# A change to a kernel

A Trainium2 kernel in Tile for eight cores. Each change is traced through the code before it is run; then its result is given, and at the end why.

## The inputs

From the reference program:

~~~python
kernel_name = 'mk_seq_preln_d1_jaxref_r8_d4a0fb'
~~~

The reference program's inputs, by name, type and shape, before any split over the cores:

~~~text
L0_attn_x: bfloat16 [2, 1024, 128]
L0_attn_Wq: bfloat16 [512, 128]
L0_attn_Wk: bfloat16 [512, 128]
L0_attn_Wv: bfloat16 [1024, 128]
L0_attn_Wg: bfloat16 [1024, 128]
L0_attn_Wo: bfloat16 [128, 1024]
L0_attn_gn_weight: bfloat16 [1024]
L0_attn_gn_bias: bfloat16 [1024]
L0_ffn_centroids: bfloat16 [8, 128]
L0_ffn_ln_g: bfloat16 [8, 128]
L0_ffn_ln_b: bfloat16 [8, 128]
L0_ffn_W1: bfloat16 [8, 128, 512]
L0_ffn_b1: bfloat16 [8, 512]
L0_ffn_W2: bfloat16 [8, 512, 128]
L0_ffn_b2: bfloat16 [8, 128]
~~~

## The kernel

This version passes the check below. Lines that stand in the diff are not repeated here, as marked.

~~~python
import numpy as np
import ml_dtypes
import concourse.bass as bass
import concourse.tile as tile
from concourse import mybir
from concourse.kernels.custom_comms.operand import get_peer_info
from concourse.libnrt import PhysicalAddress, ArmIdentity
BF = mybir.dt.bfloat16
F32 = mybir.dt.float32
ALU = mybir.AluOpType
ACT = mybir.ActivationFunctionType
AX = mybir.AxisListType
GROUPS = [list(range(8))]
EPS = 1e-5
NH, HD, VD, TL = 8, 64, 128, 256
def input_shard_spec():
    return {"L0_attn_x": ("core_a", ("core_b", "hbm"), None)}
def _consts():
    bf = ml_dtypes.bfloat16
    ident = np.eye(128, dtype=np.float32)
    cen = ident - 1.0 / 128
# ... lines 22 to 27 stand in the diff
    for r in range(8):
        for c in range(2):
            t = 256 * (r % 4) + c * 128 + s
            ang = t[:, None] * inv[None, :]
            for qk in range(2):
                g = gam[None, :] ** (t[:, None] * (1.0 if qk else -1.0))
                if qk:
                    g = g * HD**-0.5
# ... lines 36 to 48 stand in the diff
    sb = es.enter_context(tc.tile_pool(name="sb", bufs=1))
    wk = es.enter_context(tc.tile_pool(name="wk", bufs=3))
    pt = es.enter_context(tc.tile_pool(name="pt", bufs=3, space=bass.MemoryType.PSUM))
    po = es.enter_context(tc.tile_pool(name="po", bufs=4, space=bass.MemoryType.PSUM))
    pp = es.enter_context(tc.tile_pool(name="pp", bufs=1, space=bass.MemoryType.PSUM))
    def psum(shape, dt=F32, name="b"):
# ... lines 55 to 61 stand in the diff
    cb = sb.tile([128, 384], BF, name="cb_s")
    Y.dma_start(out=cb[:], in_=cb_d[:, :])
    ident, cen, mask = cb[:, 0:128], cb[:, 128:256], cb[:, 256:384]
    def wload(key, n, eng):
        w = sb.tile([128, n, 128], BF, name="w_" + key)
        eng.dma_start(out=w[:], in_=ins["L0_attn_" + key].rearrange("(p n) h -> p n h", n=n))
        return w
# ... lines 69 to 102 stand in the diff
    V.memset(rcv[:], 0.0)
    eps = sb.tile([128, 1], F32, name="eps")
    V.memset(eps[:], EPS)
    ones = sb.tile([128, 1], BF, name="ones")
    G.memset(ones[:], 1.0)
    mhalf = sb.tile([128, 2], F32, name="mhalf")
    G.memset(mhalf[:], -0.5)
    iota8 = sb.tile([8, 1], F32, name="iota8")
    G.iota(iota8[:], pattern=[[0, 1]], base=0, channel_multiplier=1, allow_small_or_imprecise_dtypes=True)
    P = pp.tile([128, 512], F32, name="P")
# ... lines 113 to 133 stand in the diff
    def ev_w(p, n, name, eng):
        t = sb.tile([128, n * 128], BF, name=name)
        pv = p[:].rearrange("h (n p) -> h p n", n=n)
# ... lines 137 to 144 stand in the diff
    wvT = sb.tile([128, 1024], BF, name="wvT")
    def tr_v(j):
        p = psum([128, 512])
        for i in range(4):
            T.matmul(p[:, i * 128 : i * 128 + 128], wv_n[:, j * 4 + i, :], cen, start=True, stop=True)
# ... lines 150 to 171 stand in the diff
        b = wk.tile([128, 8, 2, 32], BF, name="rb")
# ... lines 173 to 197 stand in the diff
    def state(dst, c, first):
        for pr in range(4):
            for hp in range(2):
                h = pr * 2 + hp
                T.matmul(
                    dst[64 * hp : 64 * hp + 64, pr, :],
                    kr[c][:, h * 64 : h * 64 + 64],
                    v[c][:, h * 128 : h * 128 + 128],
                    start=(first and pr == 0), stop=True, skip_group_check=True,
                )
# ... lines 208 to 263 stand in the diff
    sg = sb.tile([128, 4, 2, 256], BF, name="sg")
    def gate(j):
        p = psum([128, 2, 256])
# ... lines 267 to 286 stand in the diff
            for hp in range(2):
                T.matmul(
                    sp[c, hp][:, pr, :],
                    kT[64 * hp : 64 * hp + 64, pr, c * 128 : c * 128 + 128],
# ... lines 291 to 297 stand in the diff
        sm[c, hp] = m
    def mask_s(c, hp):
        m0 = sb.tile([128, 4, 128], BF, name=f"sr{c}{hp}")
        S.copy(m0[:], sp[c, hp][:])
# ... lines 302 to 344 stand in the diff
                for j in (j0, j1):
                    h = BANKS[j][i]
                    lo = 64 * (h % 2)
                    if part == 0:
                        T.matmul(
                            oT[j][:, i, :], sinv[lo : lo + 64, h // 2, :], qT[lo : lo + 64, h // 2, :],
                            start=(i == 0), stop=False, skip_group_check=True,
                        )
                    else:
                        T.matmul(
                            oT[j][:, i, 128:256], s0[lo : lo + 64, h // 2, :], qT[lo : lo + 64, h // 2, 128:256],
                            start=False, stop=False, skip_group_check=True,
                        )
    def local(j):
        for i, h in enumerate(BANKS[j]):
            for c in range(2):
                T.matmul(
                    oT[j][:, i, c * 128 : c * 128 + 128],
                    v[c][:, h * 128 : h * 128 + 128],
                    sm[c, h % 2][:, h // 2, :],
                    start=False, stop=True, skip_group_check=True,
                )
    def evac(j):
# ... lines 368 to 373 stand in the diff
                T.matmul(
# ... lines 375 to 494 stand in the diff
        hT = wk.tile([128, 4, 256], BF, name="hT")
        ps2 = []
        for f2 in range(2):
            p = psumo([128, 2, 256])
            ps2.append(p)
# ... lines 500 to 579 stand in the diff
    if not _BY_LOGICAL:
        for k in range(128):
            a = ArmIdentity(k, n=128)
            _BY_LOGICAL[a.logical] = a.pa
    return _BY_LOGICAL[logical]
~~~

## The check

Each version is built for the chip and then run in the instruction-level simulator with its race detector on. The run must end, and the outputs must be finite and agree with the reference within bounds. A version can fail by a data race, a semaphore race, a deadlock, NaN or inf, wrong values, a read of memory that it has not written, or a refusal by the build. The simulator fills memory that was never written with NaN and refuses most reads of bytes that still belong to an earlier tile. Tile gives a tile its slot at its first write; tiles of one tag take their slots in the order in which the code first writes them, while other ready work may be reordered; a deadlock over slots is found when the kernel is built.

## Change 1, to the kernel above

~~~diff
--- before.py
+++ after.py
@@ -22,6 +22,11 @@
     s = np.arange(128)
     mask = (s[None, :] >= s[:, None]).astype(np.float32)
     cb = np.concatenate([ident, cen, mask], axis=1).astype(bf)
+    perm = np.zeros((128, 2, 2, 128), np.float32)
+    for c in range(2):
+        for t in range(128):
+            perm[t, c, t % 2, 64 * c + t // 2] = 1.0
+    perm = perm.reshape(128, 512).astype(bf)
     gam = 1.0 - np.exp2(-5.0 - np.arange(NH))
     inv = 1.0 / 10000.0 ** (np.arange(0, HD, 2) / HD)
     tab = np.zeros((8, 128, 2, 2, 2, NH, 32), np.float64)
@@ -36,13 +41,14 @@
                 tab[r, :, qk, c, 0] = g[:, :, None] * np.cos(ang)[:, None, :]
                 tab[r, :, qk, c, 1] = g[:, :, None] * np.sin(ang)[:, None, :]
     tab = tab.reshape(8, 128, 2, 1024).astype(np.float32).astype(bf)
-    return cb, tab
+    return cb, tab, perm
 def kernel(tc, ins, outs):
     nc = tc.nc
     V, S, G, T, Y = nc.vector, nc.scalar, nc.gpsimd, nc.tensor, nc.sync
-    cb_np, tab_np = _consts()
+    cb_np, tab_np, perm_np = _consts()
     cb_d = nc.inline_tensor(cb_np, name="cb")
     tab_d = nc.inline_tensor(tab_np, name="tab")
+    perm_d = nc.inline_tensor(perm_np, name="perm")
     out = outs[0]
     from contextlib import ExitStack
     es = ExitStack()
@@ -55,7 +61,7 @@
         return pt.tile(shape, dt, name=name, tag="b")
     def psumo(shape, dt=F32, name="o"):
         return po.tile(shape, dt, name=name, tag="o")
-    order = es.enter_context(tc.manual_schedule())
+    es.enter_context(tc.manual_schedule())
     S.preload_act_table(ACT.Silu)
     x = sb.tile([128, 2, 128], BF, name="x")
     Y.dma_start(out=x[:], in_=ins["L0_attn_x"][0].rearrange("(c p) h -> p c h", p=128))
@@ -69,34 +75,34 @@
     wk_n = wload("Wk", 4, Y)
     wv_n = sb.tile([128, 8, 128], BF, name="w_Wv")
     wv_v = ins["L0_attn_Wv"].rearrange("(n p) h -> p n h", p=128)
-    S.dma_start(out=wv_n[:, 0:4], in_=wv_v[:, 0:4])
+    Y.dma_start(out=wv_n[:, 0:4], in_=wv_v[:, 0:4])
     tab = sb.tile([128, 2, 2, 2, 8, 32], BF, name="tab_s")
     tabf = tab[:].rearrange("p q c s h f -> p q (c s h f)")
-    pid = Y.partition_id()
-    Y.dma_start(out=tabf[:, 0], in_=tab_d[bass.ds(pid, 1), :, 0, :].rearrange("r p f -> (r p) f"))
-    S.dma_start(out=wv_n[:, 4:8], in_=wv_v[:, 4:8])
+    pid = S.partition_id()
+    S.dma_start(out=tabf[:, 0], in_=tab_d[bass.ds(pid, 1), :, 0, :].rearrange("r p f -> (r p) f"))
+    Y.dma_start(out=wv_n[:, 4:8], in_=wv_v[:, 4:8])
+    wo_n = sb.tile([128, 1024], BF, name="wo_n")
+    Y.dma_start(out=wo_n[:], in_=ins["L0_attn_Wo"][:, :])
     wq_n = wload("Wq", 4, Y)
-    Y.dma_start(out=tabf[:, 1], in_=tab_d[bass.ds(pid, 1), :, 1, :].rearrange("r p f -> (r p) f"))
-    wg_n = wload("Wg", 8, Y)
-    small = sb.tile([8, 5, 128], BF, name="small")
+    S.dma_start(out=tabf[:, 1], in_=tab_d[bass.ds(pid, 1), :, 1, :].rearrange("r p f -> (r p) f"))
+    gw_b = sb.tile([128, 1024], BF, name="gw_b")
+    gb_b = sb.tile([128, 1024], BF, name="gb_b")
+    def bload(t, key):
+        Y.dma_start(out=t[:], in_=ins[key].rearrange("(o c) -> o c", o=1).broadcast_to([128, 1024]))
+    bload(gw_b, "L0_attn_gn_weight")
+    small = sb.tile([8, 3, 128], BF, name="small")
     b1n = sb.tile([8, 512], BF, name="b1n")
     b2n = sb.tile([8, 128], BF, name="b2n")
-    wo_n = sb.tile([128, 1024], BF, name="wo_n")
-    Y.dma_start(out=small[:, 0], in_=ins["L0_attn_gn_weight"].rearrange("(h v) -> h v", h=8))
-    Y.dma_start(out=small[:, 1], in_=ins["L0_attn_gn_bias"].rearrange("(h v) -> h v", h=8))
-    Y.dma_start(out=small[:, 4], in_=ins["L0_ffn_centroids"][:, :])
-    Y.dma_start(out=wo_n[:], in_=ins["L0_attn_Wo"][:, :])
-    Y.dma_start(out=small[:, 2], in_=ins["L0_ffn_ln_g"][:, :])
-    Y.dma_start(out=small[:, 3], in_=ins["L0_ffn_ln_b"][:, :])
+    Y.dma_start(out=small[:, 0], in_=ins["L0_ffn_centroids"][:, :])
+    wg_n = wload("Wg", 8, Y)
+    Y.dma_start(out=small[:, 1], in_=ins["L0_ffn_ln_g"][:, :])
+    Y.dma_start(out=small[:, 2], in_=ins["L0_ffn_ln_b"][:, :])
     Y.dma_start(out=b1n[:], in_=ins["L0_ffn_b1"][:, :])
     Y.dma_start(out=b2n[:], in_=ins["L0_ffn_b2"][:, :])
+    bload(gb_b, "L0_attn_gn_bias")
     w1 = sb.tile([128, 8, 512], BF, name="w1")
     w2 = sb.tile([128, 8, 4, 128], BF, name="w2")
-    for g in range(2):
-        Y.dma_start(out=w1[:, g * 4 : g * 4 + 4], in_=ins["L0_ffn_W1"][g * 4 : g * 4 + 4].rearrange("e d f -> d e f"))
-        Y.dma_start(
-            out=w2[:, g * 4 : g * 4 + 4], in_=ins["L0_ffn_W2"][g * 4 : g * 4 + 4].rearrange("e (p j) d -> p e j d", j=4)
-        )
+    perm = sb.tile([128, 2, 2, 128], BF, name="perm_s")
     warm = sb.tile([128, 512], BF, name="warm")
     V.memset(warm[:], 0.0)
     rcv = sb.tile([128, 3, 512], BF, name="rcv")
@@ -113,21 +119,28 @@
     def spin(n, cols=512):
         for _ in range(n):
             T.matmul(P[:, 0:cols], warm[:, 0:128], warm[:, 0:cols], start=True, stop=True)
-    spin(6)
+    spin(7)
+    cx = ExitStack()
+    cc = cx.enter_context(
+        tc.collective(replica_groups=GROUPS, sems=1, shared_outs=[rcv[:]], alternate_barrier_sems=True)
+    )
     st = sb.tile([128, 2, 6], F32, name="st")
     mv = sb.tile([128, 2, 2], F32, name="mv")
     rs = sb.tile([128, 2], F32, name="rs")
+    xc = sb.tile([128, 2, 128], BF, name="xc")
     xh = sb.tile([128, 2, 128], BF, name="xh")
     for c in range(2):
         V.bn_stats(st[:, c, :], x[:, c, :])
     for c in range(2):
         V.bn_aggr(mv[:, c, :], st[:, c, :])
+    for c in range(2):
+        V.tensor_scalar(xc[:, c, :], x[:, c, :], mv[:, c, 0:1], None, ALU.subtract)
     V.tensor_scalar(rs[:], mv[:, :, 1], EPS, None, ALU.add)
     G.tensor_tensor(rs[:], rs[:], mhalf[:], ALU.pow)
-    for c in range(2):
-        V.tensor_scalar(xh[:, c, :], x[:, c, :], mv[:, c, 0:1], rs[:, c : c + 1], ALU.subtract, ALU.mult)
-    def tr_w(w, n):
-        p = psum([128, n * 128], BF)
+    gat = sb.tile([128, 8, 256], BF, name="gat")
+    G.memset(gat[:], 0.0)
+    def tr_w(w, n, pool):
+        p = pool([128, n * 128], BF)
         for i in range(n):
             T.transpose(p[:, i * 128 : i * 128 + 128], w[:, i, :], ident)
         return p
@@ -137,8 +150,11 @@
         tv = t[:].rearrange("h (p n) -> h p n", n=n)
         (S.copy if eng is S else V.tensor_copy)(tv, pv)
         return t
-    wk_p = tr_w(wk_n, 4)
+    wk_p = tr_w(wk_n, 4, psum)
     wkT = ev_w(wk_p, 4, "wkT", S)
+    xc_p = psumo([128, 256], BF, name="xc_p")
+    for c in range(2):
+        T.transpose(xc_p[:, c * 128 : c * 128 + 128], xc[:, c, :], ident)
     xr_p = psum([128, 256], BF)
     for c in range(2):
         T.transpose(xr_p[:, c * 128 : c * 128 + 128], x[:, c, :], ident)
@@ -150,22 +166,19 @@
         return p
     wv0_p = tr_v(0)
     S.copy(wvT[:, 0:512], wv0_p[:])
-    xT_p = psumo([128, 256], BF, name="xT_p")
-    for c in range(2):
-        T.transpose(xT_p[:, c * 128 : c * 128 + 128], xh[:, c, :], ident)
+    xcT = sb.tile([128, 256], BF, name="xcT")
+    V.tensor_copy(xcT[:], xc_p[:])
     xrT = sb.tile([128, 256], BF, name="xrT")
     V.tensor_copy(xrT[:], xr_p[:])
-    xT = sb.tile([128, 256], BF, name="xT")
-    V.tensor_copy(xT[:], xT_p[:])
-    wv1_p = tr_v(1)
-    V.tensor_copy(wvT[:, 512:1024], wv1_p[:])
+    for c in range(2):
+        V.tensor_scalar(xh[:, c, :], xc[:, c, :], rs[:, c : c + 1], None, ALU.mult)
     def proj(wT, c, pool):
         p = pool([128, 512])
-        T.matmul(p[:], xT[:, c * 128 : c * 128 + 128], wT, start=True, stop=True)
+        T.matmul(p[:], xcT[:, c * 128 : c * 128 + 128], wT, start=True, stop=True)
         return p
-    def raw_of(p, eng=S):
+    def raw_of(p, c):
         raw = wk.tile([128, 8, 2, 32], BF, name="raw")
-        S.copy(raw[:].rearrange("p h t f -> p (h t f)"), p[:])
+        S.activation(raw[:].rearrange("p h t f -> p (h t f)"), p[:], ACT.Copy, scale=rs[:, c : c + 1])
         return raw
     def rot_mul(raw, idx, c):
         a = wk.tile([128, 8, 2, 32], BF, name="ra")
@@ -173,25 +186,35 @@
         V.tensor_mul(a[:], raw[:], tab[:, idx, c, 0].unsqueeze(2).broadcast_to([128, 8, 2, 32]))
         V.tensor_mul(b[:], raw[:], tab[:, idx, c, 1].unsqueeze(2).broadcast_to([128, 8, 2, 32]))
         return a, b
-    def rot_add(ab, nm, engs):
+    def rot_add(ab, nm):
         a, b = ab
         o = sb.tile([128, 8, 2, 32], BF, name=nm)
-        engs[0].tensor_sub(o[:, :, 0, :], a[:, :, 0, :], b[:, :, 1, :])
-        engs[1].tensor_add(o[:, :, 1, :], a[:, :, 1, :], b[:, :, 0, :])
+        V.tensor_sub(o[:, :, 0, :], a[:, :, 0, :], b[:, :, 1, :])
+        V.tensor_add(o[:, :, 1, :], a[:, :, 1, :], b[:, :, 0, :])
         return o[:].rearrange("p h t f -> p (h t f)")
     k_p = [proj(wkT[:], c, psumo) for c in range(2)]
-    kraw = [raw_of(k_p[0]), raw_of(k_p[1])]
+    kraw = [raw_of(k_p[c], c) for c in range(2)]
     v = [sb.tile([128, 1024], BF, name=f"v{c}") for c in range(2)]
-    for c in range(2):
-        for j in range(2):
-            p = proj(wvT[:, j * 512 : j * 512 + 512], c, psum)
-            S.copy(v[c][:, j * 512 : j * 512 + 512], p[:])
-    wq_p = tr_w(wq_n, 4)
+    def vproj(c, j):
+        p = proj(wvT[:, j * 512 : j * 512 + 512], c, psum)
+        S.activation(v[c][:, j * 512 : j * 512 + 512], p[:], ACT.Copy, scale=rs[:, c : c + 1])
+    xh_p = psumo([128, 256], BF, name="xh_p")
+    for c in range(2):
+        T.transpose(xh_p[:, c * 128 : c * 128 + 128], xh[:, c, :], ident)
+    xT = sb.tile([128, 256], BF, name="xT")
+    V.tensor_copy(xT[:], xh_p[:])
+    vproj(0, 0)
+    wv1_p = tr_v(1)
+    vproj(1, 0)
     kr = []
     ab = rot_mul(kraw[0], 0, 0)
-    kr.append(rot_add(ab, "kr0", (V, G)))
+    V.tensor_copy(wvT[:, 512:1024], wv1_p[:])
+    kr.append(rot_add(ab, "kr0"))
     ab = rot_mul(kraw[1], 0, 1)
-    kr.append(rot_add(ab, "kr1", (V, G)))
+    kr.append(rot_add(ab, "kr1"))
+    vproj(0, 1)
+    vproj(1, 1)
+    wq_p = tr_w(wq_n, 4, psumo)
     wqT = ev_w(wq_p, 4, "wqT", V)
     A0 = psumo([128, 4, 128], name="A0")
     A = psumo([128, 4, 128], name="A")
@@ -208,56 +231,75 @@
     def tp(src, c, p):
         for i in range(4):
             T.transpose(p[:, i, c * 128 : c * 128 + 128], src[c][:, i * 128 : i * 128 + 128], ident)
+    kT_p = psum([128, 4, 256], BF)
+    tp(kr, 0, kT_p)
+    tp(kr, 1, kT_p)
     state(A0, 0, True)
     state(A, 0, True)
-    kT_p = psum([128, 4, 256], BF)
-    tp(kr, 0, kT_p)
     state(A, 1, False)
-    tp(kr, 1, kT_p)
     snd = sb.tile([128, 512], BF, name="snd")
     S.copy(snd[:], A[:].rearrange("p a b -> p (a b)"))
+    S.copy(w1[:, 0, 0:1], snd[:, 0:1])
+    kT = sb.tile([128, 4, 256], BF, name="kT")
+    V.tensor_copy(kT[:], kT_p[:])
+    for g in range(2):
+        Y.dma_start(out=w1[:, g * 4 : g * 4 + 4], in_=ins["L0_ffn_W1"][g * 4 : g * 4 + 4].rearrange("e d f -> d e f"))
+    for g in range(2):
+        Y.dma_start(
+            out=w2[:, g * 4 : g * 4 + 4], in_=ins["L0_ffn_W2"][g * 4 : g * 4 + 4].rearrange("e (p j) d -> p e j d", j=4)
+        )
+    Y.dma_start(out=perm[:].rearrange("p c a q -> p (c a q)"), in_=perm_d[:, :])
+    woWn = sb.tile([128, 1024], BF, name="woWn")
+    woBn = sb.tile([128, 1024], BF, name="woBn")
+    RI = sb.tile([128, 136], BF, name="RI")
+    idf = sb.tile([128, 128], F32, name="idf")
+    G.tensor_mul(woWn[:], wo_n[:], gw_b[:])
+    (sem,) = cc.sems
+    for arm in tc.SwitchCoreId([mybir.EngineType.Pool], n=128):
+        me = arm.logical % 8
+        base = arm.logical - me
+        r = me % 4
+        for d in range(3):
+            if r + d + 1 < 4:
+                info = get_peer_info(arm.pa, _pa_of(arm, base + me + d + 1))
+                cc.remote_dma(
+                    rcv[:, d, :], snd[:], remote_sem=sem, pid=info.peer_pid,
+                    routing_id=info.peer_routing_id, dma_engine_mask=info.peer_dma_mask,
+                )
+        if r == 3:
+            cc.wait_entry_barrier(synchronizes=[rcv[:]])
+        n = sum(bin(get_peer_info(_pa_of(arm, base + me - d - 1), arm.pa).peer_dma_mask).count("1") for d in range(r))
+        if n:
+            cc.wait_inc(sem, n, acquire=[rcv[:]])
+    cx.close()
+    cc = cx.enter_context(
+        tc.collective(replica_groups=GROUPS, sems=1, shared_outs=[gat[:]], alternate_barrier_sems=True)
+    )
+    q_p = [proj(wqT[:], c, psumo) for c in range(2)]
+    qraw = [raw_of(q_p[c], c) for c in range(2)]
     s0 = sb.tile([128, 4, 128], BF, name="s0")
     S.copy(s0[:], A0[:])
-    kT = sb.tile([128, 4, 256], BF, name="kT")
-    V.tensor_copy(kT[:], kT_p[:])
-    with tc.collective(replica_groups=GROUPS, sems=1, shared_outs=[rcv[:]], alternate_barrier_sems=True) as cc:
-        (sem,) = cc.sems
-        for arm in tc.SwitchCoreId([mybir.EngineType.Pool], n=128):
-            me = arm.logical % 8
-            base = arm.logical - me
-            r = me % 4
-            for d in range(3):
-                if r + d + 1 < 4:
-                    info = get_peer_info(arm.pa, _pa_of(arm, base + me + d + 1))
-                    cc.remote_dma(
-                        rcv[:, d, :], snd[:], remote_sem=sem, pid=info.peer_pid,
-                        routing_id=info.peer_routing_id, dma_engine_mask=info.peer_dma_mask,
-                    )
-            if r == 3:
-                cc.wait_entry_barrier(synchronizes=[rcv[:]])
-            n = sum(bin(get_peer_info(_pa_of(arm, base + me - d - 1), arm.pa).peer_dma_mask).count("1") for d in range(r))
-            if n:
-                cc.wait_inc(sem, n, acquire=[rcv[:]])
-    gat = sb.tile([128, 8, 256], BF, name="gat")
-    G.memset(gat[:], 0.0)
-    q_p = [proj(wqT[:], c, psumo) for c in range(2)]
-    qraw = [raw_of(q_p[0]), raw_of(q_p[1])]
-    wg_p = tr_w(wg_n, 8)
+    wg_p = tr_w(wg_n, 8, psum)
     wgT = ev_w(wg_p, 8, "wgT", S)
-    vT_p = psum([128, 72], BF)
-    for i in range(5):
+    vT_p = psum([128, 56], BF)
+    for i in range(3):
         T.transpose(vT_p[:, i * 8 : i * 8 + 8], small[:, i, :], ident[0:8, 0:8])
     b1v = b1n[:].rearrange("e (p j) -> e j p", j=4)
-    b1Tv = vT_p[:, 40:72].rearrange("p (j e) -> p j e", j=4)
+    b1Tv = vT_p[:, 24:56].rearrange("p (j e) -> p j e", j=4)
     for j in range(4):
         T.transpose(b1Tv[:, j, :], b1v[:, j, :], ident[0:8, 0:8])
     qr = []
     ab = rot_mul(qraw[0], 1, 0)
-    qr.append(rot_add(ab, "qr0", (V, V)))
+    qr.append(rot_add(ab, "qr0"))
     ab = rot_mul(qraw[1], 1, 1)
-    qr.append(rot_add(ab, "qr1", (V, V)))
-    qT_p = psumo([128, 4, 256], BF, name="qT_p")
-    tp(qr, 0, qT_p)
+    qr.append(rot_add(ab, "qr1"))
+    vT = sb.tile([128, 24], BF, name="vT")
+    V.tensor_copy(vT[:], vT_p[:, 0:24])
+    cent, lnb = vT[:, 0:8], vT[:, 16:24]
+    lng = sb.tile([128, 8], F32, name="lng")
+    V.tensor_copy(lng[:], vT_p[:, 8:16])
+    b1T = sb.tile([128, 32], F32, name="b1T")
+    V.tensor_copy(b1T[:].rearrange("p (e j) -> p e j", j=4), vT_p[:, 24:56].rearrange("p (j e) -> p e j", j=4))
     BANKS = [(0, 2), (1, 3), (4, 6), (5, 7)]
     JO = [0, 2, 1, 3]
     bank_of = {h: (j, i) for j, hs in enumerate(BANKS) for i, h in enumerate(hs)}
@@ -267,20 +309,16 @@
         for i, h in enumerate(BANKS[j]):
             T.matmul(p[:, i, :], wgT[:, h * 128 : h * 128 + 128], xT[:], start=True, stop=True)
         S.activation(sg[:, j], p[:], ACT.Silu)
+    qT_p = psumo([128, 4, 256], BF, name="qT_p")
+    tp(qr, 0, qT_p)
     gate(0)
+    gate(2)
     tp(qr, 1, qT_p)
     qT = sb.tile([128, 4, 256], BF, name="qT")
     V.tensor_copy(qT[:], qT_p[:])
-    vT = sb.tile([128, 40], BF, name="vT")
-    V.tensor_copy(vT[:], vT_p[:, 0:40])
-    gnw, gnb, lnb, cent = vT[:, 0:8], vT[:, 8:16], vT[:, 24:32], vT[:, 32:40]
-    lng = sb.tile([128, 8], F32, name="lng")
-    V.tensor_copy(lng[:], vT_p[:, 16:24])
-    b1T = sb.tile([128, 32], F32, name="b1T")
-    V.tensor_copy(b1T[:].rearrange("p (e j) -> p e j", j=4), vT_p[:, 40:72].rearrange("p (j e) -> p e j", j=4))
     sm = {}
     sp = {}
-    for c in range(2):
+    def scores(c):
         for hp in range(2):
             sp[c, hp] = psumo([128, 4, 128], name="sc")
         for pr in range(4):
@@ -291,7 +329,6 @@
                     qT[64 * hp : 64 * hp + 64, pr, c * 128 : c * 128 + 128],
                     start=True, stop=True,
                 )
-    gate(2)
     def mask_v(c, hp):
         m = sb.tile([128, 4, 128], BF, name=f"sm{c}{hp}")
         V.tensor_mul(m[:], sp[c, hp][:], mask.unsqueeze(1).broadcast_to([128, 4, 128]))
@@ -302,43 +339,44 @@
         m = sb.tile([128, 4, 128], BF, name=f"sm{c}{hp}")
         G.affine_select(m[:], m0[:], pattern=[[0, 4], [1, 128]], compare_op=ALU.is_ge, fill=0.0, base=0, channel_multiplier=-1)
         sm[c, hp] = m
+    G.tensor_copy(RI[:, 0:128], ident)
+    G.tensor_copy(idf[:], ident)
+    scores(0)
+    scores(1)
     mask_v(0, 0)
-    mask_s(1, 0)
+    mask_v(1, 0)
     mask_v(0, 1)
-    mask_v(1, 1)
+    mask_s(1, 1)
     gate(1)
     gate(3)
-    S.preload_act_table(ACT.Sqrt)
+    G.tensor_mul(woBn[:], wo_n[:], gb_b[:])
     sin = sb.tile([128, 512], BF, name="sin")
     V.tensor_add(sin[:], rcv[:, 0, :], rcv[:, 1, :])
     V.tensor_add(sin[:], sin[:], rcv[:, 2, :])
     sinv = sin[:].rearrange("p (a b) -> p a b", a=4)
     cc_p = psum([128, 8])
     T.matmul(cc_p[:], cen, cent, start=True, stop=True)
-    RI = sb.tile([128, 136], BF, name="RI")
     clo = sb.tile([128, 8], BF, name="clo")
-    idf = sb.tile([128, 128], F32, name="idf")
-    G.tensor_copy(RI[:, 0:128], ident)
-    G.tensor_copy(idf[:], ident)
     V.tensor_copy(RI[:, 128:136], cc_p[:])
     V.tensor_sub(clo[:], cc_p[:], RI[:, 128:136])
-    woT_p = psum([128, 8, 128], BF)
-    for h in range(8):
-        T.transpose(woT_p[:, h, :], wo_n[:, h * 128 : h * 128 + 128], ident)
-    wc_p = psum([128, 8, 8])
-    for h in range(8):
-        T.matmul(wc_p[:, h, :], wo_n[:, h * 128 : h * 128 + 128], RI[:, 128:136], start=True, stop=False)
-        T.matmul(wc_p[:, h, :], wo_n[:, h * 128 : h * 128 + 128], clo[:], start=False, stop=True)
-    woW = sb.tile([128, 8, 136], BF, name="woW")
-    woB = sb.tile([128, 8, 136], BF, name="woB")
-    V.tensor_mul(woW[:, :, 0:128], woT_p[:], gnw.unsqueeze(2).broadcast_to([128, 8, 128]))
-    V.tensor_mul(woW[:, :, 128:136], wc_p[:], gnw.unsqueeze(2).broadcast_to([128, 8, 8]))
+    def wo_tr(wn, name, eng):
+        t = sb.tile([128, 8, 136], BF, name=name)
+        p = psum([128, 8, 128], BF)
+        for h in range(8):
+            T.transpose(p[:, h, :], wn[:, h * 128 : h * 128 + 128], ident)
+        pc = psum([128, 8, 8])
+        for h in range(8):
+            T.matmul(pc[:, h, :], wn[:, h * 128 : h * 128 + 128], RI[:, 128:136], start=True, stop=False)
+            T.matmul(pc[:, h, :], wn[:, h * 128 : h * 128 + 128], clo[:], start=False, stop=True)
+        f = S.copy if eng is S else V.tensor_copy
+        f(t[:, :, 0:128], p[:])
+        f(t[:, :, 128:136], pc[:])
+        return t
     oT = {}
     for j in JO:
         oT[j] = psumo([128, 2, 256], name="oT")
     yw = sb.tile([128, 4, 512], BF, name="yw")
     sq = sb.tile([128, 4, 512], BF, name="sq")
-    ss_p = psum([128, 2, 8])
     def cross(j0, j1):
         for i in range(2):
             for part in range(2):
@@ -368,6 +406,31 @@
         of = oT[j][:].rearrange("p a b -> p (a b)")
         S.activation(sq[:, j], of, ACT.Square)
         V.tensor_mul(yw[:, j], of, sg[:, j].rearrange("p a b -> p (a b)"))
+    woW = wo_tr(woWn, "woW", S)
+    S.preload_act_table(ACT.Sqrt)
+    cross(0, 1)
+    cross(2, 3)
+    for j in JO:
+        local(j)
+    evac(0)
+    evac(2)
+    woB = wo_tr(woBn, "woB", V)
+    evac(1)
+    evac(3)
+    Pv = P[:, 0:272].rearrange("p (c n) -> p c n", c=2)
+    for c in range(2):
+        xs = xrT[:, c * 128 : c * 128 + 128]
+        T.matmul(Pv[:, c, :], xs, RI[:], start=(c == 0), stop=False, skip_group_check=True)
+        T.matmul(Pv[:, c, 128:136], xs, clo[:], start=False, stop=False, skip_group_check=True)
+    def gate_bias():
+        for c in range(2):
+            for h in range(8):
+                j, i = bank_of[h]
+                T.matmul(
+                    Pv[:, c, :], sg[:, j, i, c * 128 : c * 128 + 128], woB[:, h, :],
+                    start=False, stop=False, skip_group_check=True,
+                )
+    ss_p = psum([128, 2, 8])
     def sums(j):
         for i in range(2):
             for c in range(2):
@@ -375,120 +438,115 @@
                     ss_p[:, c, j * 2 + i : j * 2 + i + 1], sq[:, j, i * 256 + c * 128 : i * 256 + c * 128 + 128], ones[:],
                     start=True, stop=True,
                 )
-    cross(0, 1)
-    cross(2, 3)
-    for j in JO:
-        local(j)
-    for j in JO[0:2]:
-        evac(j)
-    V.tensor_mul(woB[:, :, 0:128], woT_p[:], gnb.unsqueeze(2).broadcast_to([128, 8, 128]))
-    V.tensor_mul(woB[:, :, 128:136], wc_p[:], gnb.unsqueeze(2).broadcast_to([128, 8, 8]))
-    for j in JO[2:4]:
-        evac(j)
-    Pv = P[:, 0:272].rearrange("p (c n) -> p c n", c=2)
-    for c in range(2):
-        xs = xrT[:, c * 128 : c * 128 + 128]
-        T.matmul(Pv[:, c, :], xs, RI[:], start=(c == 0), stop=False, skip_group_check=True)
-        T.matmul(Pv[:, c, 128:136], xs, clo[:], start=False, stop=False, skip_group_check=True)
-        for h in range(8):
-            j, i = bank_of[h]
-            T.matmul(
-                Pv[:, c, :], sg[:, j, i, c * 128 : c * 128 + 128], woB[:, h, :],
-                start=False, stop=False, skip_group_check=True,
-            )
-    for j in JO:
-        sums(j)
-    rg = sb.tile([128, 2, 8], F32, name="rg")
-    S.activation(rg[:], ss_p[:], ACT.Sqrt, bias=eps[:], scale=1.0 / 128)
-    V.reciprocal(rg[:], rg[:])
     w1g = sb.tile([128, 8, 512], BF, name="w1g")
-    for e in range(8):
+    for e in range(5):
         G.tensor_scalar(w1g[:, e], w1[:, e], lng[:, e : e + 1], None, ALU.mult)
     w1v = w1[:].rearrange("d e (p j) -> d e j p", j=4)
     w1gv = w1g[:].rearrange("d e (p j) -> d e j p", j=4)
     HJ = [(j, i) for j in JO for i in range(2)]
     groups = [(g0, range(g0, min(g0 + 3, 8)), c) for g0 in (0, 3, 6) for c in range(2)]
     ph = {}
-    for g0, ks, c in groups:
-        p = psumo([128, 3, 136], name="ph") if g0 < 6 else psum([128, 3, 136])
-        for k in ks:
-            j, i = HJ[k]
-            T.matmul(
-                p[:, k - g0, :], yw[:, j, i * 256 + c * 128 : i * 256 + c * 128 + 128], woW[:, BANKS[j][i], :],
-                start=True, stop=True,
-            )
-        ph[g0, c] = p
+    def heads(g0):
+        for g, ks, c in groups:
+            if g == g0:
+                p = psumo([128, 3, 136], name="ph") if g0 < 6 else psum([128, 3, 136])
+                for k in ks:
+                    j, i = HJ[k]
+                    T.matmul(
+                        p[:, k - g0, :], yw[:, j, i * 256 + c * 128 : i * 256 + c * 128 + 128], woW[:, BANKS[j][i], :],
+                        start=True, stop=True,
+                    )
+                ph[g0, c] = p
+    heads(0)
+    for j in JO:
+        sums(j)
+    rg = sb.tile([128, 2, 8], F32, name="rg")
+    S.activation(rg[:], ss_p[:], ACT.Sqrt, bias=eps[:], scale=1.0 / 128)
+    V.reciprocal(rg[:], rg[:])
+    heads(3)
+    heads(6)
+    gate_bias()
     us = {}
     rgk = [j * 2 + i for j, i in HJ]
+    rgo = rg[:].rearrange("p c (a b i) -> p c b a i", a=2, b=2)
+    rgs = sb.tile([128, 2, 8], F32, name="rgs")
+    V.tensor_copy(rgs[:].rearrange("p c (b a i) -> p c b a i", a=2, b=2), rgo)
     for g0, ks, c in groups:
         u = sb.tile([128, 3, 136], BF, name=f"u{c}{g0}")
-        for k in ks:
-            sc_ = rg[:, c, rgk[k] : rgk[k] + 1]
-            if c == 0 or g0 == 6:
-                V.tensor_scalar(u[:, k - g0], ph[g0, c][:, k - g0], sc_, None, ALU.mult)
-            else:
-                S.activation(u[:, k - g0], ph[g0, c][:, k - g0], ACT.Copy, scale=sc_)
+        n = len(ks)
+        if c == 0 or g0 == 6:
+            V.tensor_mul(u[:, 0:n], ph[g0, c][:, 0:n], rgs[:, c, g0 : g0 + n].unsqueeze(2).broadcast_to([128, n, 136]))
+        else:
+            for k in ks:
+                S.activation(u[:, k - g0], ph[g0, c][:, k - g0], ACT.Copy, scale=rg[:, c, rgk[k] : rgk[k] + 1])
         us[g0, c] = u
-    for c in range(2):
-        for g0 in (0, 3, 6):
+    for g0 in (0, 3, 6):
+        for c in range(2):
             for k in range(g0, min(g0 + 3, 8)):
                 T.matmul(Pv[:, c, :], ident, us[g0, c][:, k - g0, :], start=False, stop=(k == 7), skip_group_check=True)
-    st2 = sb.tile([128, 2, 6], F32, name="st2")
-    mv2 = sb.tile([128, 2, 2], F32, name="mv2")
-    va = sb.tile([128, 2, 2], F32, name="va")
-    xn = sb.tile([128, 2, 128], BF, name="xn")
-    mx = sb.tile([128, 2, 8], F32, name="mx")
-    ix = sb.tile([128, 2, 8], mybir.dt.uint32, name="ix")
-    ixb = sb.tile([128, 2], BF, name="ixb")
-    for c in range(2):
-        V.bn_stats(st2[:, c, :], Pv[:, c, 0:128])
-    for c in range(2):
-        V.bn_aggr(mv2[:, c, :], st2[:, c, :])
-    V.tensor_scalar(va[:, 1, :], mv2[:, :, 1], 1.0 + EPS, EPS * EPS, ALU.mult, ALU.add)
-    V.tensor_scalar(va[:, 0, :], mv2[:, :, 1], EPS, None, ALU.add)
-    S.activation(va[:], va[:], ACT.Sqrt)
-    for c in range(2):
-        V.max(mx[:, c, :], Pv[:, c, 128:136])
-    for c in range(2):
-        V.max_index(ix[:, c, :], mx[:, c, :], Pv[:, c, 128:136])
-    V.tensor_copy(ixb[:], ix[:, :, 0])
-    V.reciprocal(va[:], va[:])
-    ib_p = psumo([128, 256], BF)
-    for c in range(2):
-        T.transpose(ib_p[:, c * 128 : c * 128 + 128], ixb[:, c : c + 1].broadcast_to([128, 128]), ident)
-    idxB = sb.tile([128, 256], BF, name="idxB")
-    S.copy(idxB[:], ib_p[:])
-    xnT_p = psumo([128, 256], BF)
-    for c in range(2):
-        V.tensor_scalar(xn[:, c, :], Pv[:, c, 0:128], mv2[:, c, 0:1], va[:, 1, c : c + 1], ALU.subtract, ALU.mult)
-        T.transpose(xnT_p[:, c * 128 : c * 128 + 128], xn[:, c, :], ident)
-    xnT = sb.tile([128, 256], BF, name="xnT")
-    V.tensor_copy(xnT[:], xnT_p[:])
-    xm = {}
-    def sel(e, eng):
-        xm[e] = sb.tile([128, 256], BF, name=f"xm{e}")
-        if eng is V:
-            V.scalar_tensor_tensor(xm[e][:], idxB[:], float(e), xnT[:], ALU.is_equal, ALU.mult)
-        else:
-            hit = sb.tile([128, 256], BF, name=f"hit{e}")
-            G.tensor_scalar(hit[:], idxB[:], float(e), None, ALU.is_equal)
-            G.tensor_mul(xm[e][:], hit[:], xnT[:])
-    ohT = sb.tile([8, 256], F32, name="ohT")
-    sel(0, V)
-    sel(1, V)
-    sel(2, V)
-    for e in range(3, 8):
-        sel(e, G)
     b1_p = psum([128, 32])
     for e in range(8):
         for j in range(4):
             T.matmul(b1_p[:, e * 4 + j : e * 4 + j + 1], w1v[:, e, j, :], lnb[:, e : e + 1], start=True, stop=True)
     b1s = sb.tile([128, 32], F32, name="b1s")
+    rb1 = sb.tile([128, 32], BF, name="rb1")
+    st2 = sb.tile([128, 2, 6], F32, name="st2")
+    mv2 = sb.tile([128, 2, 2], F32, name="mv2")
+    va = sb.tile([128, 2, 2], F32, name="va")
+    nb = sb.tile([128, 2], F32, name="nb")
+    xn = sb.tile([128, 2, 128], BF, name="xn")
+    mx = sb.tile([128, 2, 8], F32, name="mx")
+    ix = sb.tile([128, 2, 8], mybir.dt.uint32, name="ix")
+    ixb = sb.tile([128, 2], BF, name="ixb")
+    for c in range(2):
+        V.bn_stats(st2[:, c, :], Pv[:, c, 0:128])
+    for c in range(2):
+        V.bn_aggr(mv2[:, c, :], st2[:, c, :])
+    V.tensor_scalar(va[:, 1, :], mv2[:, :, 1], 1.0 + EPS, EPS * EPS, ALU.mult, ALU.add)
+    V.tensor_scalar(va[:, 0, :], mv2[:, :, 1], EPS, None, ALU.add)
+    S.activation(va[:], va[:], ACT.Sqrt)
+    for c in range(2):
+        V.max(mx[:, c, :], Pv[:, c, 128:136])
+    for c in range(2):
+        V.max_index(ix[:, c, :], mx[:, c, :], Pv[:, c, 128:136])
+    V.reciprocal(va[:], va[:])
+    V.scalar_tensor_tensor(nb[:], mv2[:, :, 0], -1.0, va[:, 1, :], ALU.mult, ALU.mult)
+    V.tensor_copy(ixb[:], ix[:, :, 0])
+    V.tensor_scalar(xn[:, 0, :], Pv[:, 0, 0:128], mv2[:, 0, 0:1], va[:, 1, 0:1], ALU.subtract, ALU.mult)
+    S.activation(xn[:, 1, :], Pv[:, 1, 0:128], ACT.Identity, bias=nb[:, 1:2], scale=va[:, 1, 1:2])
+    ib_p = psumo([128, 256], BF)
+    for c in range(2):
+        T.transpose(ib_p[:, c * 128 : c * 128 + 128], ixb[:, c : c + 1].broadcast_to([128, 128]), ident)
+    xnT_p = psumo([128, 256], BF)
+    for c in range(2):
+        T.transpose(xnT_p[:, c * 128 : c * 128 + 128], xn[:, c, :], ident)
+    idxB = sb.tile([128, 256], BF, name="idxB")
+    V.tensor_copy(idxB[:], ib_p[:])
+    xnT = sb.tile([128, 256], BF, name="xnT")
+    S.copy(xnT[:], xnT_p[:])
+    xm = {}
+    def sel(e, eng, src):
+        xm[e] = sb.tile([128, 256], BF, name=f"xm{e}")
+        if eng is V:
+            V.scalar_tensor_tensor(xm[e][:], idxB[:], float(e), src[:], ALU.is_equal, ALU.mult)
+        else:
+            hit = sb.tile([128, 256], BF, name=f"hit{e}")
+            G.tensor_scalar(hit[:], idxB[:], float(e), None, ALU.is_equal)
+            G.tensor_mul(xm[e][:], hit[:], src[:])
+    ohT = sb.tile([8, 256], F32, name="ohT")
     V.tensor_add(b1s[:], b1_p[:], b1T[:])
-    rb1 = sb.tile([128, 32], BF, name="rb1")
     V.tensor_scalar_max(rb1[:], b1s[:], 0.0)
-    acc = sb.tile([128, 2, 128], F32, name="acc")
-    sc = sb.tile([128, 2, 2], F32, name="scl")
+    sel(0, V, xnT_p)
+    sel(1, V, xnT_p)
+    for e in (5, 6, 7):
+        sel(e, G, xnT)
+    cT_p = psum([128, 8])
+    for e2 in range(8):
+        for j in range(4):
+            T.matmul(
+                cT_p[:, e2 : e2 + 1], w2[:, e2, j, :], rb1[:, e2 * 4 + j : e2 * 4 + j + 1],
+                start=(j == 0), stop=(j == 3),
+            )
     y_p = psum([128, 2, 128], name="y")
     hts = {}
     def up(e):
@@ -500,80 +558,90 @@
             for f in range(2):
                 ft = f2 * 2 + f
                 T.matmul(p[:, f, :], w1gv[:, e, ft, :], xm[e][:], start=True, stop=True)
+        on_v = (1, 3) if e % 4 else (3,)
         for ft in range(4):
             bias = b1s[:, e * 4 + ft : e * 4 + ft + 1]
             p = ps2[ft // 2][:, ft % 2, :]
-            if ft % 2 == 0:
+            if ft in on_v:
+                V.tensor_scalar(hT[:, ft, :], p, bias, 0.0, ALU.add, ALU.max)
+            else:
                 S.activation(hT[:, ft, :], p, ACT.Relu, bias=bias, scale=1.0)
-            else:
-                V.tensor_scalar(hT[:, ft, :], p, bias, 0.0, ALU.add, ALU.max)
         hts[e] = hT
     def down(e):
-        for c in range(2):
+        for a in range(2):
             for ft in range(4):
                 T.matmul(
-                    y_p[:, c, :], hts[e][:, ft, c * 128 : c * 128 + 128], w2[:, e, ft, :],
-                    start=(e == 0 and c == 0 and ft == 0), stop=(e == 7 and ft == 3), skip_group_check=True,
+                    y_p[:, a, :], hts[e][:, ft, a::2], w2[:, e, ft, :],
+                    start=(e == 0 and a == 0 and ft == 0), stop=(e == 7 and ft == 3), skip_group_check=True,
                 )
+    acc = sb.tile([128, 2, 128], F32, name="acc")
+    ahi = sb.tile([128, 2, 128], BF, name="ahi")
+    alo = sb.tile([128, 2, 128], BF, name="alo")
+    sc = sb.tile([128, 2, 2], F32, name="scl")
     up(0)
+    sel(2, V, xnT)
     up(1)
     ct = sb.tile([128, 8], F32, name="ct")
     tot = sb.tile([128, 1], F32, name="tot")
     crow = sb.tile([8, 128], F32, name="crow")
     for e in range(8):
+        if e == 0:
+            V.tensor_reduce(tot[:], cT_p[:], AX.X, ALU.add)
+            V.tensor_scalar(ct[:], cT_p[:], tot[:], None, ALU.subtract)
+            V.tensor_scalar(sc[:, 0, :], va[:, 0, :], 1.0, None, ALU.add)
+            V.tensor_mul(sc[:, 1, :], va[:, 0, :], mv2[:, :, 0])
+        if e in (0, 1):
+            sel(e + 3, V, xnT)
+        if e < 3:
+            V.tensor_scalar(w1g[:, e + 5], w1[:, e + 5], lng[:, e + 5 : e + 6], None, ALU.mult)
         down(e)
         if e + 2 < 8:
             up(e + 2)
-        if e == 0:
-            cT_p = psum([128, 8])
-            for e2 in range(8):
-                for j in range(4):
-                    T.matmul(
-                        cT_p[:, e2 : e2 + 1], w2[:, e2, j, :], rb1[:, e2 * 4 + j : e2 * 4 + j + 1],
-                        start=(j == 0), stop=(j == 3),
-                    )
-            V.tensor_reduce(tot[:], cT_p[:], AX.X, ALU.add)
-            V.tensor_scalar(ct[:], cT_p[:], tot[:], None, ALU.subtract)
+        if e == 1:
             V.tensor_scalar(ohT[:], idxB[0:8, :], iota8[:], None, ALU.is_equal)
         if e == 2:
             cr_p = psum([8, 128])
             T.transpose(cr_p[:], ct[:], idf[:])
             V.tensor_add(crow[:], cr_p[:], b2n[:])
-            V.tensor_scalar(sc[:, 0, :], va[:, 0, :], 1.0, None, ALU.add)
-            V.tensor_mul(sc[:, 1, :], va[:, 0, :], mv2[:, :, 0])
-        if e in (3, 4):
-            c = e - 3
+        if e in (2, 3):
+            c = e - 2
             V.tensor_scalar(
                 acc[:, c, :], Pv[:, c, 0:128], sc[:, 0, c : c + 1], sc[:, 1, c : c + 1], ALU.mult, ALU.subtract
             )
-        if e == 5:
-            for c in range(2):
-                T.matmul(
-                    y_p[:, c, :], ohT[:, c * 128 : c * 128 + 128], crow[:], start=False, stop=False, skip_group_check=True
-                )
+        if e == 4:
+            G.tensor_copy(ahi[:], acc[:])
+            G.tensor_sub(alo[:], acc[:], ahi[:])
+            for a in range(2):
+                T.matmul(y_p[:, a, :], ohT[:, a::2], crow[:], start=False, stop=False, skip_group_check=True)
+        if e == 6:
+            for a in range(2):
+                for c in range(2):
+                    for t in (ahi, alo):
+                        T.matmul(
+                            y_p[:, a, :], perm[:, c, a, :], t[:, c, :], start=False, stop=False, skip_group_check=True
+                        )
     mine = sb.tile([128, 2, 128], BF, name="mine")
-    for c in range(2):
-        V.tensor_add(mine[:, c, :], y_p[:, c, :], acc[:, c, :])
-    with tc.collective(replica_groups=GROUPS, sems=1, shared_outs=[gat[:]], alternate_barrier_sems=True) as cc:
-        (sem,) = cc.sems
-        for arm in tc.SwitchCoreId([mybir.EngineType.Pool], n=128):
-            me = arm.logical % 8
-            base = arm.logical - me
-            info = get_peer_info(arm.pa, _pa_of(arm, base))
-            if me:
-                cc.remote_dma(
-                    gat[:, me, :], mine[:], remote_sem=sem, pid=info.peer_pid,
-                    routing_id=info.peer_routing_id, dma_engine_mask=info.peer_dma_mask,
-                )
-            else:
-                G.tensor_copy(gat[:, 0, :], mine[:].rearrange("p a b -> p (a b)"))
-                cc.wait_entry_barrier(synchronizes=[gat[:]])
-                n = sum(bin(get_peer_info(_pa_of(arm, base + k), arm.pa).peer_dma_mask).count("1") for k in range(1, 8))
-                cc.wait_inc(sem, n, acquire=[gat[:]])
-    ov = out[:, :, :].flatten().rearrange("(r c p h) -> p r c h", r=8, c=2, p=128)
-    gv = gat[:].rearrange("p r (c h) -> p r c h", c=2)
-    Y.dma_start(out=ov[:, 0:4], in_=gv[:, 0:4])
-    S.dma_start(out=ov[:, 4:8], in_=gv[:, 4:8])
+    V.tensor_copy(mine[:, 0, :], y_p[:, 0, :])
+    S.copy(mine[:, 1, :], y_p[:, 1, :])
+    (sem,) = cc.sems
+    for arm in tc.SwitchCoreId([mybir.EngineType.Pool], n=128):
+        me = arm.logical % 8
+        base = arm.logical - me
+        info = get_peer_info(arm.pa, _pa_of(arm, base))
+        if me:
+            cc.remote_dma(
+                gat[:, me, :], mine[:], remote_sem=sem, pid=info.peer_pid,
+                routing_id=info.peer_routing_id, dma_engine_mask=info.peer_dma_mask,
+            )
+        else:
+            G.tensor_copy(gat[:, 0, :], mine[:].rearrange("p a b -> p (a b)"))
+            cc.wait_entry_barrier(synchronizes=[gat[:]])
+            n = sum(bin(get_peer_info(_pa_of(arm, base + k), arm.pa).peer_dma_mask).count("1") for k in range(1, 8))
+            cc.wait_inc(sem, n, acquire=[gat[:]])
+    cx.close()
+    ov = out[:, :, :].flatten().rearrange("(r q f) -> q r f", r=8, q=128)
+    Y.dma_start(out=ov[:, 0:4], in_=gat[:, 0:4])
+    S.dma_start(out=ov[:, 4:8], in_=gat[:, 4:8])
     es.close()
 _BY_LOGICAL = {}
 def _pa_of(arm, logical):
~~~

### Trace

1. The diff in order.
- `_consts`: adds `perm` [128,512].
- Loads: table DMAs move to S, the Wv halves to Y. `gw_b` and `gb_b` arrive broadcast, `small` shrinks to 3 rows, and W1/W2 loads move later.
- Front: the first collective opens early. `xc`, `xcT` are new and `rs` is applied after the projections. `gat` is cleared early.
- Projections: `raw_of` and `vproj` take a scale, and tags "b" and "o" are reordered.
- Middle: `kT_p`, then a one-column write of `w1`; the exchange; the second collective opens through the same `cx`; scores and gates are reordered.
- Wo: `woWn`, `woBn` are scaled before transposition; `wo_tr` is used twice.
- Heads: `rgs`, one multiply per group on V, `gate_bias` later.
- Experts: `sel` sources, `cT_p` earlier, stride-2 token split, `ahi`/`alo` through `perm`.
- Output: a new view of `out`.

2. Tag "b", 3 slots. First writes run: wk_p, xr_p, wv0_p, v00, wv1_p, v10, v01, v11, kT_p, wg_p, vT_p, gate 0, 2, 1, 3, cc_p, woW p, pc, woB p, pc, ss_p, two ph6, b1_p, cT_p, y_p, cr_p. Does any tile need a slot whose reader is issued later? v00 takes wk_p's, read by `ev_w`; wv1_p takes xr_p's, read by the `xrT` copy; v11 takes wv1_p's, read by the `wvT[:, 512:1024]` copy ahead of it. Gate 0 takes kT_p's, and gate 1 takes vT_p's after all three V copies. woB p takes cc_p's; ss_p takes the woW pc slot. b1_p takes ss_p's, read by the Sqrt activation. cT_p and y_p take the ph6 slots, read by the `u` multiplies. cr_p takes b1_p's, read into `b1s`. Every releasing read precedes its successor's first write in the text.

3. Tag "o", 4 slots: xc_p, k0, k1, xh_p, wq_p, A0, A, q0, q1, qT_p, four scores, four oT, ph0 and ph3 pairs, ib_p, xnT_p, then pairs from `up`. qT_p takes A0's slot. `S.copy(s0[:], A0[:])` follows the q reads but precedes `tp(qr, 0, qT_p)`. The fourth score tile takes qT_p's, after `V.tensor_copy(qT[:], qT_p[:])`. oT tiles are first written 0, 1, 2, 3 after all masks. `up(0)` takes the ph3 slots; `up(1)` takes ib_p and xnT_p, whose readers `idxB`, `xnT`, `sel(0, V, xnT_p)`, `sel(1, V, xnT_p)` are all earlier. With `P` that is 3+4+1 = 8 banks, so no slot cycle appears.

4. Cross-engine order. Pool waits in the exchange before `idf`, the mask and `woBn`; its send needs `snd`, which depends on kr and v only, and nothing those need sits behind the wait. `rs` (pow), the memsets and `woWn` precede it. Each core's send to higher ranks comes ahead of its own `wait_inc`, so ranks form a chain of sends that do not depend on receives.

5. Collectives. Is a remote write possible before a local clear? `V.memset(rcv[:], 0.0)` precedes the first entry with `shared_outs=[rcv[:]]`, and `G.memset(gat[:], 0.0)` precedes the second entry. The second opens after `cx.close()`, so the lifetimes follow one another as before. Rank 3 and core 0 still call `wait_entry_barrier`. The counts still sum engine masks over 1 to 3 or 7 senders. `cx` is empty after closing and can accept a new context. The local copy touches `gat[:, 0]`, senders touch rows 1 to 7.

6. The write `S.copy(w1[:, 0, 0:1], snd[:, 0:1])` looks like corruption. The DMA `w1[:, 0:4]` that follows covers that column, and the overlap is a WAW dependence that Tile tracks. It delays the load, and later readers see W1.

7. Scaling. For token t, k = rs[t]·(xc[t]·Wk). In `proj` the output partition is the token, so `scale=rs[:, c : c + 1]` is per token: correct for k, q and v. The gate has tokens on the free axis and uses `xT`, built from `xh`, which already carries rs. All three readers of `xcT` go through a scaled activation.

8. Wo. `wo_n` is [out, (h v)], and the weight runs along (h v); the broadcast row multiplies each column. After transposition row v of head h carries gw[h,v], as the old `gnw.unsqueeze(2)` did. The logits columns come from the scaled slice times RI and clo, matching the old product up to bf16 rounding placement. RI[:,0:128] is written by Pool and 128:136 by V before the Pv matmuls.

9. rgs. HJ has j = 0, 2, 1, 3. With j = 2a+b, the (b, a) order gives 0, 2, 1, 3, so `rgs[:, c, k]` belongs to the head at `HJ[k]`. The source has steps 8, 2, 4, 1 over four free dimensions; the Trainium skill describes an operand as a 4-D layout with the partition count separate, so this fits. `tensor_mul` has one PSUM input, and so do both early `sel` calls.

10. `small`: rows 0, 1, 2 are centroids, ln_g, ln_b; vT columns 0:8, 8:16, 16:24 match `cent`, `lng`, `lnb`, and b1 sits at 24:56 of 56.

11. Expert schedule. `w1g` 0 to 4 come from Pool; 5, 6, 7 from V at e = 0, 1, 2, before `up(5)` at e = 3. xm[2] precedes `up(2)`; xm[3] is made at e = 0 before `up(3)` at e = 1; xm[4] at e = 1 before `up(4)`; 5 to 7 on Pool well earlier. hT has 3 buffers: `up(3)` reuses expert 0's after `down(0)`.

12. Token split. `perm[t, c, t%2, 64c+t//2]`: c=0, t=0 goes to a=0, q=0; c=0, t=127 to a=1, q=63; c=1, t=127 to a=1, q=127. Token 2q+a equals 128c+t each time. hT and ohT use `a::2`, the same map. The flat output view puts q at 256 elements, two tokens of 128: consistent.

13. y_p accumulation. The only start is e=0, a=0, ft=0. The Trainium skill's PSUM page says that clears the whole bank's bits, so a=1 overwrites first and then adds. ohT, crow, ahi and alo terms at e=4 and e=6 follow, and `acc` is finished at e=3. `va`, `mv2` and `nb` precede their reads. In `P`, start at c=0 clears the spin's bits; c=1 overwrites, then `gate_bias` and the u terms add.

14. Engine legality. New Pool operations (`woWn`, `woBn`, `ahi`, `alo`) touch SBUF only. V and S both read `P`, xnT_p and y_p; these are tracked tiles and same-bank accesses are serialized. New tiles add roughly 11 KiB per partition, small.

15. Weighing: no step produced a fault. The riskiest new access is the early collective on `gat`, closed by the memset ahead of entry; residual risk lies in collective scoping and in rounding that could flip a routing choice. A pass is forecast.

Verdict before the run: it passes the check (chance of passing: 77 in 100).

### Result

The version passed the check.

## Why change 1 passed

A near version read memory that it had not written, or went out of bounds:

~~~text
concourse.bass_interp.WorkerFailure: Worker process crashed during simulation: 1 (exit code 1), 2 (exit code 1), 3 (exit code 1), 4 (exit code 1), 5 (exit code 1), 6 (exit code 1), 7 (exit code 1), 8 (exit code 1)
Worker 1 raised RuntimeError: Attempt to read data for sbuf tensor w1g_867 (id: 82) accessed memory that's uninitialized
(The other workers' errors are in this exception's `raised`, and on stderr.)
~~~

From that version to this one:

~~~diff
--- before.py
+++ after.py
@@ -593,4 +593,6 @@
         if e in (0, 1):
             sel(e + 3, V, xnT)
+        if e < 3:
+            V.tensor_scalar(w1g[:, e + 5], w1[:, e + 5], lng[:, e + 5 : e + 6], None, ALU.mult)
         down(e)
         if e + 2 < 8:
~~~

The buffer at stake is `w1g`. In this change Pool's loop shrinks from `for e in range(8)` to `for e in range(5)`, so it scales experts 0 to 4 only. The rest depends on the added lines in the expert loop: `if e < 3:` with `V.tensor_scalar(w1g[:, e + 5], w1[:, e + 5], ...)`. At e = 0, 1 and 2 they write slices 5, 6 and 7, so 5 + 3 = 8 slices are covered.

The reader is `T.matmul(p[:, f, :], w1gv[:, e, ft, :], xm[e][:], ...)` in `up`. `up(e + 2)` runs after `down(e)`, so `up(5)` is issued at e = 3, `up(6)` at e = 4 and `up(7)` at e = 5. Each is at least one trip after the write of slice 5, 6 and 7 (three trips in each case), and Tile orders the tracked read after the write.

The near version differs by those two lines alone. Its message, that `w1g_867` "accessed memory that's uninitialized", fits. The message names no reading instruction; the matmuls of `up(5)` are likely the first. The old kernel was protected by its full Pool loop over 8. The deciding rule, that never-written memory may as a rule not be read, comes from the check and the message.

On a chip. No chip run of this version is shown, and a pass in the simulator leaves that open.

The trace in hindsight. The forecast was right. Step 11 decided it: it puts slices 0 to 4 on Pool and 5, 6, 7 on V at e = 0, 1, 2, ahead of `up(5)` at e = 3, and the recount agrees.

One point of step 4 can be made more exact. Step 4 says "Pool waits in the exchange before `idf`, the mask and `woBn`". `cc.wait_inc` itself by default executes nothing and holds no engine, so Pool's wait there is not that call's own; later accesses of `rcv`, such as `V.tensor_add(sin[:], rcv[:, 0, :], rcv[:, 1, :])`, also wait for the count. Its finding of no cycle stands.

The slot, perm and head orders of steps 2, 3, 9 and 12 recount correctly. The doubts step 15 left, collective scoping and routing flips from rounding, are settled by the pass for the simulator and this input only.

To carry over. When a loop that fills a buffer is shortened and the remainder moves to another engine inside a later loop, add up the slices both parts write and check each moved write is issued before the first trip that reads its slice.
